# A change to a kernel

A Trainium2 kernel in raw Bass. Each change is traced through the code before it is run; then its result is given, and at the end why.

## The inputs

The reference program's inputs, by name, type and shape:

~~~text
x: float32 [2, 128, 64, 64]
L0_conv_g1: float32 [128]
L0_conv_be1: float32 [128]
L0_conv_g2: float32 [128]
L0_conv_be2: float32 [128]
L0_conv_g3: float32 [128]
L0_conv_be3: float32 [128]
L0_conv_g4: float32 [128]
L0_conv_be4: float32 [128]
L0_conv_qkv_w: float32 [384, 128]
L0_conv_qkv_b: float32 [384]
L0_conv_rpb: float32 [4, 13, 13]
L0_conv_proj_w: float32 [128, 128]
L0_conv_proj_b: float32 [128]
L0_conv_w1: float32 [128, 128]
L0_conv_bl1: float32 [128]
L0_conv_w2: float32 [128, 128]
L0_conv_bl2: float32 [128]
L0_conv_w3: float32 [128, 128]
L0_conv_bl3: float32 [128]
L1_attn_W: float32 [384, 128]
L1_attn_b: float32 [384]
L1_ffn_router_w: float32 [128, 8]
L1_ffn_router_b: float32 [8]
L1_ffn_expert_w: float32 [8, 128, 128]
L1_ffn_expert_b: float32 [8, 128]
~~~

## The kernel

This version passes the check below. Parts that the changes do not touch are left out, as marked.

~~~python
from contextlib import ExitStack
import numpy as np
import concourse.bass as bass
from concourse import mybir
F32 = mybir.dt.float32
BF16 = mybir.dt.bfloat16
ALU = mybir.AluOpType
ACT = mybir.ActivationFunctionType
AX_X = mybir.AxisListType.X
B, C, H, W = 2, 128, 64, 64
TOK = H * W
HEADS, DH, K = 4, 32, 7
GROUPS = 32
NE = 8
P = 128
# ... lines 16 to 18 left out
NK = KR * KC
# ... lines 20 to 24 left out
CHK = CHR * KC
# ... lines 26 to 30 left out
NQ = QR * QC
BLK = 512
BROWS = BLK // W
NBLK = B * TOK // BLK
T = BLK // P
FAR = -1.0e30
VEC = ["g1", "be1", "g2", "be2", "g3", "be3", "g4", "be4", "bq", "bk", "bv", "bp", "bl1", "bl3", "lbq", "lbk", "bl2"]
VI = {n: i for i, n in enumerate(VEC)}
# ... lines 39 to 44 left out
def wait(eng, sem, value):
    if isinstance(value, int) and value <= 0:
        return
    eng.wait_ge(sem, value)
def settle(eng, passed):
    eng.sem_inc(passed, 1)
def build(nc, x, kept, prep, rows, rpb, laT, expw, rw, rb, expb, out):
    ctx = ExitStack()
    with ctx:
        names = {}
        def sb(stack, name, shape, dt=F32):
            return stack.enter_context(nc.sbuf_tensor(name, shape, dt))
        def ps(stack, name, shape=(P, 512), dt=F32):
            return stack.enter_context(nc.psum_tensor(name, list(shape), dt))
        def sem(name):
            assert name not in names
            names[name] = ctx.enter_context(nc.semaphore(name))
            return names[name]
        passed = {n: sem(f"passed_{n}") for n in ("dve", "pool")}
        X = sb(ctx, "X", [P, B, TOK])
        keep = sb(ctx, "keep", [P, len(VEC) + 5 * P])
        vec = keep[:, 0:len(VEC)]
        WP, ident, groupavg, center, causal = (keep[:, len(VEC) + k * P:len(VEC) + (k + 1) * P] for k in range(5))
        halfneg = sb(ctx, "halfneg", [P, 4])
# ... lines 69 to 75 stand in the diff
        W2 = sb(ctx, "W2", [P, P])
        W3 = sb(ctx, "W3", [P, P])
        bias3 = sb(ctx, "bias3", [96, len(BIAS), P], BF16)
        ones3 = sb(ctx, "ones3", [96, P], BF16)
        LW = sb(ctx, "LW", [P, 3, P])
        EW = sb(ctx, "EW", [P, NE * P])
        RW = sb(ctx, "RW", [P, NE])
        RB = sb(ctx, "RB", [P, NE])
        EBX = sb(ctx, "EBX", [T * NE, T, P])
        rank = sb(ctx, "rank", [P, T, NE])
        zero3 = sb(ctx, "zero3", [96, B * (P + 1)], BF16)
# ... lines 87 to 92 stand in the diff
        KEY = sb(attn_mem, "KEY", [P, B, KH, PW])
        WQ = sb(attn_mem, "WQ", [P, P])
        WK = sb(attn_mem, "WK", [P, P])
        WV = sb(attn_mem, "WV", [P, P])
        bq = sb(attn_mem, "bq", [P, 1])
# ... lines 98 to 100 left out
        with ExitStack() as mem:
            prep_in = sb(mem, "prep_in", [P, 7, P])
            wqkv_in, w123_in, wp_in = prep_in[:, 0:3, :], prep_in[:, 3:6, :], prep_in[:, 6, :]
            w1g = sb(mem, "w1g", [P, P])
            w1c = sb(mem, "w1c", [P, P])
            w3g = sb(mem, "w3g", [P, P])
# ... lines 107 to 112 stand in the diff
            bhi = sb(mem, "bhi", [1, 2, len(BIAS), P], BF16)
            bres = sb(mem, "bres", [1, 2, len(BIAS), P])
            stat = sb(mem, "stat", [P, B, 8, 6])
            mv = sb(mem, "mv", [P, B, 2])
# ... lines 117 to 120 left out
            rslot = sb(mem, "rslot", [P, B, BLK])
# ... lines 122 to 126 left out
            yn = sb(mem, "yn", [P, B, BLK])
            TA = [ps(mem, f"TA{i}") for i in range(4)]
            TB = [ps(mem, f"TB{i}") for i in range(B)]
# ... lines 130 to 137 left out
            x_in = [[sem(f"x_in{b}{c}") for c in range(XPARTS)] for b in range(B)]
            kept_in, prep_ready, row_in = sem("kept_in"), sem("prep_ready"), sem("row_in")
            far_set, far_out = sem("far_set"), sem("far_out")
            columns_out, table_out, table_in = sem("columns_out"), sem("table_out"), sem("table_in")
            table_neg, pads_set, const_set = sem("table_neg"), sem("pads_set"), sem("const_set")
            gn_stats, gn_mean, gn_mom, gn_avg, gn_copied = (
                sem(n) for n in ("gn_stats", "gn_mean", "gn_mom", "gn_avg", "gn_copied"))
            gn_sq, gn_var, gn_rstd, gn_done = (sem(n) for n in ("gn_sq", "gn_var", "gn_rstd", "gn_done"))
            w_scaled, prep_cols, prep_mat, cols_done = (sem(n) for n in ("w_scaled", "prep_cols", "prep_mat", "cols_done"))
            w1c_done, prep_bv, bpc_done, prep_rows, rows_done, split_done, wpz_done = (
                sem(n) for n in ("w1c_done", "prep_bv", "bpc_done", "prep_rows", "rows_done", "split_done", "wpz_done"))
            r_ready, r_turned, y_stats, y_mv, y_ve, y_rstd, y_ready, y_turned, y_stored, k_made, k_stored = (
                sem(n) for n in ("r_ready", "r_turned", "y_stats", "y_mv", "y_ve", "y_rstd", "y_ready", "y_turned",
                                 "y_stored", "k_made", "k_stored"))
            y_nb, y_ready2, rest_done, res_done = (sem(n) for n in ("y_nb", "y_ready2", "rest_done", "res_done"))
# ... lines 153 to 161 left out
            def _(sp):
                sp.dma_start(keep[:], kept).then_inc(kept_in, 16)
                sp.dma_start(prep_in[:], prep).then_inc(prep_ready, 16)
                for b in range(B):
                    for c in range(XPARTS):
                        part = slice(c * TOK // XPARTS, (c + 1) * TOK // XPARTS)
                        sp.dma_start(X[:, b, part], x[b][:, part]).then_inc(x_in[b][c], 16)
# ... lines 169 to 174 left out
                for cc, c0 in enumerate((0, QC, W - QC)):
# ... lines 176 to 181 left out
                for rc, r0 in enumerate((0, QR, H - QR)):
# ... lines 183 to 192 left out
            def _(pool):
# ... lines 194 to 209 left out
                nc.gpsimd.tensor_tensor(bres[:, 0], brow[:], bhi[:, 0], ALU.subtract).then_inc(rest_done, 1)
                pool.wait_ge(rest_done, 1)
                pool.wait_ge(split_done, 2)
                nc.gpsimd.tensor_tensor(bres[:, 1], bres[:, 0], bhi[:, 1], ALU.subtract).then_inc(rest_done, 1)
                pool.wait_ge(const_set, 1)
                pool.wait_ge(gn_var, 2)
                nc.gpsimd.tensor_tensor(gn_scale[:], gvar[:], halfneg[:, 0:B], ALU.pow).then_inc(gn_rstd, 1)
# ... lines 217 to 221 left out
                        wait(pool, y_ready, T // 2 * (m - 1))
                        wait(pool, y_ready2, T // 2 * (m - 1))
                        nc.gpsimd.tensor_tensor(trs[:, b, :], tve[:, b, :], halfneg[:], ALU.pow).then_inc(y_rstd, 1)
                def steps(i):
# ... lines 226 to 231 stand in the diff
                nc.gpsimd.memset(minus[:], -1.0).then_inc(preset, 1)
                nc.gpsimd.memset(va[:, :, :, P:P + 1], 1.0).then_inc(preset, 1)
                nc.gpsimd.memset(state[:], 0.0).then_inc(preset, 1)
                for e in range(NE):
                    nc.gpsimd.memset(rank[:, :, e:e + 1], float(NE - e)).then_inc(preset, 1)
            @block.scalar
            def _(act):
# ... lines 239 to 249 left out
                def normalise(i, par, d):
                    j, b = shift(i, par + d)
                    if exists(j):
                        m = B * j + b
                        wait(act, r_turned, m - 1)
                        nc.scalar.activation(rslot[:, b, :], X[:, b, bass.ds(j * BLK, BLK)], ACT.Identity,
                                             bias=gn_bias[:, b:b + 1], scale=gn_scale[:, b:b + 1]).then_inc(r_ready, 1)
# ... lines 257 to 266 left out
                def store_y(i, par):
                    j, b = shift(i, par - 3)
                    if exists(j):
                        m = B * j + b
                        wait(act, y_turned, m + 1)
                        nc.scalar.activation(Y[:, b, bass.ds(j * BROWS + PADT, BROWS), R:R + W],
                                             TB[b][:].rearrange("p (r c) -> p r c", c=W), ACT.Copy).then_inc(y_stored, 1)
                def store_k(i, par):
                    j, b = shift(i, par - 4)
                    if exists(j):
                        m = B * j + b
                        wait(act, k_made, m + 1)
                        nc.scalar.activation(KEY[:, b, bass.ds(j * BROWS + R, BROWS), R:R + W],
# ... lines 280 to 294 left out
            def _(dve):
                dve.wait_ge(kept_in, 16)
                dve.wait_ge(prep_ready, 16)
                def gain(dst, src, g, scale=None):
                    a = (scale, ALU.mult) if scale is not None else (None, ALU.bypass)
                    nc.vector.tensor_scalar(dst, src, vec[:, VI[g]:VI[g] + 1], a[0], ALU.mult, a[1]).then_inc(w_scaled, 1)
# ... lines 301 to 307 left out
                def plus(dst, a, v):
                    nc.vector.tensor_tensor(dst, a, vec[:, VI[v]:VI[v] + 1], ALU.add).then_inc(cols_done, 1)
                nc.vector.tensor_scalar(bq[:], wq_be, vec[:, VI["bq"]:VI["bq"] + 1], -DH ** -0.5, ALU.add,
                                        ALU.mult).then_inc(cols_done, 1)
                plus(bk[:], wk_be, "bk")
                plus(bvc[:], wv_be, "bv")
                plus(b3[:], w3_be, "bl3")
# ... lines 315 to 320 left out
                nc.vector.tensor_tensor(bpc[:], wp_bv, vec[:, VI["bp"]:VI["bp"] + 1], ALU.add).then_inc(bpc_done, 1)
                dve.wait_ge(prep_mat, 2)
                nc.vector.tensor_copy(WPZ[:], wpz_ps).then_inc(wpz_done, 1)
                def moments(b, parts):
                    for part in parts:
                        dve.wait_ge(x_in[b][part], 16)
                        for c in range(part * 8 // XPARTS, (part + 1) * 8 // XPARTS):
                            nc.vector.bn_stats(stat[:, b, c, :], X[:, b, c * 512:(c + 1) * 512]).then_inc(gn_stats, 1)
# ... lines 329 to 332 left out
                nc.vector.tensor_tensor(brow[:, 0, :], rp[:, 0, :], row[:, 0, :], ALU.add).then_inc(rows_done, 1)
# ... lines 334 to 341 left out
                nc.vector.tensor_tensor(gsq[:], mv[:, :, 0], mv[:, :, 0], ALU.mult).then_inc(gn_sq, 1)
                dve.wait_ge(gn_sq, 1)
                nc.vector.tensor_tensor(mom[:, :, 1], gsq[:], mv[:, :, 1], ALU.add).then_inc(gn_mom, 1)
# ... lines 345 to 348 left out
                nc.vector.tensor_tensor(gsq[:], gmom[:, :, 0], gmom[:, :, 0], ALU.mult).then_inc(gn_sq, 1)
                dve.wait_ge(gn_sq, 2)
                nc.vector.scalar_tensor_tensor(gvar[:], gmom[:, :, 1], 1e-5, gsq[:], ALU.add, ALU.subtract).then_inc(gn_var, 2)
                dve.wait_ge(gn_rstd, 1)
                nc.vector.scalar_tensor_tensor(gn_bias[:], gmom[:, :, 0], -1.0, gn_scale[:], ALU.mult, ALU.mult).then_inc(gn_done, 1)
# ... lines 354 to 359 stand in the diff
                        m = B * j + b
                        wait(dve, r_turned, m + 1)
                        wait(dve, y_mv, T * (m - 1))
                        for t in range(T):
# ... lines 364 to 373 left out
                def apply(i, par):
                    j, b = shift(i, par - 2)
                    if exists(j):
# ... lines 377 to 379 left out
                        nc.vector.scalar_tensor_tensor(tnb[:, b, :], tmv[:, b, :, 0], -1.0, trs[:, b, :], ALU.mult,
                                                       ALU.mult).then_inc(y_nb, 1)
                        wait(dve, y_turned, m - 1)
                        for t in range(T // 2):
                            nc.vector.tensor_scalar(yn[:, b, t * P:(t + 1) * P], TA[(par - 2) % 4][:, t * P:(t + 1) * P],
                                                    tmv[:, b, t, 0:1], trs[:, b, t:t + 1], ALU.subtract,
                                                    ALU.mult).then_inc(y_ready, 1)
# ... lines 387 to 392 left out
                nc.vector.tensor_scalar(tab[:], tab[:], -1.0, None, ALU.mult).then_inc(table_neg, 1)
            @block.tensor
            def _(pe):
# ... lines 396 to 422 left out
                def turn_r(i, par):
                    j, b = shift(i, par)
                    if exists(j):
# ... lines 426 to 429 left out
                        for t in range(T):
                            ins = nc.tensor.transpose(TA[par][:, t * P:(t + 1) * P], rslot[:, b, t * P:(t + 1) * P], ident)
                        ins.then_inc(r_turned, 1)
                def turn_y(i, par):
                    j, b = shift(i, par - 2)
                    if exists(j):
# ... lines 436 to 439 left out
                        for t in range(T):
                            ins = nc.tensor.transpose(TB[b][:, t * P:(t + 1) * P], yn[:, b, t * P:(t + 1) * P], ident)
                        ins.then_inc(y_turned, 1)
                def keys(i, par):
                    j, b = shift(i, par - 4)
                    if exists(j):
# ... lines 446 to 448 left out
                        mm(KP[b][:], WK[:], Y[:, b, bass.ds(j * BROWS + PADT, BROWS), R:R + W],
# ... lines 450 to 456 left out
        with ExitStack() as mem:
            ystrip = sb(mem, "ystrip", [P, B, YH, KC])
            tcur = sb(mem, "tcur", [P, B, 3, NK])
            V = sb(mem, "V", [CHK, B, NCH, P])
            S = sb(mem, "S", [P, 2, 2, NK])
# ... lines 462 to 469 left out
            SP = [ps(mem, f"SP{i}") for i in range(2)]
            PP = [ps(mem, f"PP{i}") for i in range(2)]
            OP = [ps(mem, f"OP{i}") for i in range(2)]
            QV = [ps(mem, f"QV{i}") for i in range(2)]
            VG = 3
            VBANK = (1, 1, 0)
            frames_zero = sem("frames_zero")
            strip_ready, table_ready, qv_made, q_ready, v_ready = (
                sem(n) for n in ("strip_ready", "table_ready", "qv_made", "q_ready", "v_ready"))
            s_made, scored, exp_done, rec_done, normed, p_turned, pt_ready, pv_done, attn_stored = (
                sem(n) for n in ("s_made", "scored", "exp_done", "rec_done", "normed", "p_turned", "pt_ready",
# ... lines 481 to 495 left out
            def _(sp):
# ... lines 497 to 499 left out
                sp.dma_start(RB[:], rb.broadcast_to([P, NE])).then_inc(lw_in, 16)
# ... lines 501 to 504 left out
            def _(pool):
                nc.gpsimd.memset(FR[:], 0.0).then_inc(frames_zero, 1)
                def table(i, par, d, rc):
                    s, b, m = strip_at(i, par, d)
                    if exists(s):
# ... lines 510 to 512 left out
                        nc.gpsimd.tensor_copy(tcur[:, b, rc:rc + 1, :], tab[:, bass.ds(cls, 1), rc, :]).then_inc(table_ready, 1)
                def norm(i, par, p, d):
                    s, b, m, pp, g = pair_at(i, par, p, d)
                    if exists(s):
                        wait(pool, rec_done, g + 1)
                        wait(pool, p_turned, g - 1)
                        nc.gpsimd.tensor_tensor(frames[:, pp % 2], E[:, pp % 2],
                                                erec[:, pp % 2, :].unsqueeze(2).broadcast_to([P, 2, NK]),
                                                ALU.mult).then_inc(normed, 1)
# ... lines 522 to 533 left out
            def _(dve):
                def strip(i, par, d):
                    s, b, m = strip_at(i, par, d)
                    if exists(s):
                        wait(dve, qv_made, 4 * (m - 1))
                        nc.vector.tensor_copy(ystrip[:, b], Y[:, b, :, bass.ds(s * QC, KC)]).then_inc(strip_ready, 1)
                def store_q(i, par, d, h):
                    s, b, m = strip_at(i, par, d)
                    if exists(s):
# ... lines 543 to 545 left out
                        nc.vector.tensor_scalar(Q[hs, b, :, h, :], QV[0][hs, :].rearrange("p (t q) -> p t q", q=NQ),
                                                bq[hs, :], None, ALU.add).then_inc(q_ready, 1)
                def score(i, par, p, d):
                    s, b, m, pp, g = pair_at(i, par, p, d)
                    if exists(s):
# ... lines 551 to 554 left out
                        for t in range(2):
                            tile = 2 * pp + t
                            rc = 0 if tile == 0 else 2 if tile == TILES - 1 else 1
                            nc.vector.tensor_tensor_reduce(
                                S[:, pp % 2, t, :], SP[pp % 2][:, t * NK:(t + 1) * NK], tcur[:, b, rc, :], 1.0, 3.0e38,
                                ALU.add, ALU.min, smin[:, pp % 2, t:t + 1]).then_inc(scored, 1)
# ... lines 561 to 584 left out
            def _(act):
# ... lines 586 to 610 left out
                def store_attn(i, par, d):
                    s, b, m = strip_at(i, par, d)
                    if exists(s):
                        wait(act, pv_done, PAIRS * (m + 1))
                        wait(act, strip_ready, m + 3 if not isinstance(m, int) else min(m + 3, NSTRIP))
                        nc.scalar.activation(Y[:, b, PADT:PADT + H, bass.ds(s * QC + R, QC)],
# ... lines 617 to 633 left out
            def _(pe):
# ... lines 635 to 641 left out
                def values(i, par, d, group):
                    s, b, m = strip_at(i, par, d)
                    if exists(s):
# ... lines 645 to 648 left out
                        for c in range(VG):
                            ch = VG * group + c
                            ins = mm(QV[VBANK[group]][0:CHK, c * P:(c + 1) * P],
                                     ystrip[:, b, CHR * ch:CHR * (ch + 1), :].rearrange("p r c -> p (r c)"), WV[:],
                                     start=True, stop=True)
                        ins.then_inc(qv_made, 1)
                def scores(i, par, p, d):
                    s, b, m, pp, g = pair_at(i, par, p, d)
                    if exists(s):
                        wait(pe, q_ready, HEADS * (m + 1))
                        wait(pe, scored, 2 * (g - 1))
                        for t in range(2):
                            tile = 2 * pp + t
                            ins = mm(SP[pp % 2][:, t * NK:(t + 1) * NK],
                                     Q[:, b, tile].rearrange("p h q -> p (h q)"),
                                     KEY[:, b, QR * tile:QR * tile + KR, bass.ds(s * QC, KC)], start=True, stop=True)
                        ins.then_inc(s_made, 1)
                def turn(i, par, p, d):
                    s, b, m, pp, g = pair_at(i, par, p, d)
                    if exists(s):
                        wait(pe, normed, g + 1)
                        wait(pe, pt_ready, g - 1)
                        for c in range(2):
                            for t in range(2):
                                at = (2 * c + t) * P
                                ins = nc.tensor.transpose(PP[pp % 2][0:CHK, at:at + P],
                                                          FR[:, pp % 2, (2 * t + c) * CHK:(2 * t + c + 1) * CHK], ident)
                        ins.then_inc(p_turned, 1)
                def weigh(i, par, p, d):
                    s, b, m, pp, g = pair_at(i, par, p, d)
                    if exists(s):
# ... lines 680 to 683 left out
                        for h in range(HEADS):
                            hs = slice(h * DH, (h + 1) * DH)
                            for c in range(2):
                                ins = mm(OP[b][hs, 2 * NQ * pp:2 * NQ * (pp + 1)], V[:, b, pp + c, hs],
                                         PT[:, pp % 2, c, :, hs], start=c == 0, stop=c == 1, tile_position=(0, h * DH))
                        ins.then_inc(pv_done, 1)
                def steps(i):
                    for par in range(2):
                        for p in range(PAIRS):
                            turn(i, par, p, 0)
# ... lines 694 to 707 left out
        with ExitStack() as mem:
            per = {}
            def counter(name, n=1):
                s = sem(name)
                per[name] = (s, n)
                return s
            def done(eng, name, m, n=None):
                s, each = per[name]
                m = min(m, NBLK - 1) if isinstance(m, int) else m
                wait(eng, s, each * m + (each if n is None else n))
            def two(name, shape=(BLK,)):
                return sb(mem, name, [P, B, *shape])
# ... lines 720 to 727 stand in the diff
            den, rden = two("den", (T,)), two("rden", (T,))
            td, osum = one("td"), one("osum")
            tdT, base, acc, oT = (two(n) for n in ("tdT", "base", "acc", "oT"))
            prod = sb(mem, "prod", [P, 2, 4, P])
            half = sb(mem, "half", [P, 2, 2, P])
            psum4 = two("psum4")
            gate = two("gate", (T, NE))
            gateT = sb(mem, "gateT", [T * NE, B, P])
            lg, is1, w1_, first, lg2, is2, w2_, second, ga, gb = (
                two(n, (T, NE)) for n in ("lg", "is1", "wt1", "first", "lg2", "is2", "wt2", "second", "ga", "gb"))
            top1, best1, top2, best2, gap, e2, dn, g1, g2 = (
                two(n, (T,)) for n in ("top1", "best1", "top2", "best2", "gap", "e2", "dn", "gt1", "gt2"))
            NORMS = {2: "p", 3: "x1", 4: "u", 5: "t0", 6: "t1"}
            bn = {k: two(f"bn{k}", (T, 6)) for k in NORMS}
            mvs = {k: two(f"mvs{k}", (T, 2)) for k in NORMS}
            ve = {k: two(f"ve{k}", (T,)) for k in NORMS}
            rs = {k: two(f"rs{k}", (T,)) for k in NORMS}
            nb = {k: two(f"nb{k}", (T,)) for k in (3, 5, 6)}
            nm = {k: two(f"nm{k}", (T,)) for k in nb}
            G = [ps(mem, f"G{i}") for i in range(5)]
# ... lines 748 to 755 stand in the diff
                                a_made=1, a_masked=1, num_made=T, state_made=T, state_ready=T, den_ready=2, rden_ready=1,
                                t1_ready=T, td_ready=T, td_turned=1, tdT_ready=1, logits_made=1, gated=1, e2_ready=1,
                                gate_steps=18, g_turned=1, gT_ready=1, eb_made=1, moe_made=2 * T, prods=4 * T, sums=2 * T,
                                chain=4 * T, base_ready=1, osum_ready=1, o_turned=1, oT_ready=1).items():
# ... lines 760 to 767 left out
            inc = lambda ins, name: ins.then_inc(per[name][0], 1)
            tile = lambda t: slice(t * P, (t + 1) * P)
            NPAIR = NBLK // B
            LAG = dict(pre=0, a=1, b=2, e=3, c=4, g=5, d=6, h=7, o=8)
# ... lines 772 to 790 left out
            def _(sp):
                def steps(i):
                    for par in range(2):
                        if s := stream(i, par, "o"):
                            j, b, m = s
                            done(sp, "oT_ready", m)
                            sp.dma_start(out[b][:, bass.ds(j * BLK, BLK)], oT[:, b, :]).then_inc(stored[b], 16)
# ... lines 798 to 801 left out
            def _(pool):
                tt = nc.gpsimd.tensor_tensor
                def rstd(k, s, readers):
                    if s:
# ... lines 806 to 808 left out
                        inc(tt(ve[k][:, b, :], mvs[k][:, b, :, 1], eps[:], ALU.add), f"ve{k}")
                        if k in nb:
                            done(pool, f"nb{k}", m - 2)
                            inc(tt(nm[k][:, b, :], mvs[k][:, b, :, 0], minus[:], ALU.mult), f"ve{k}")
                        done(pool, f"ve{k}", m, 1)
                        done(pool, readers, m - 2)
                        inc(tt(rs[k][:, b, :], ve[k][:, b, :], halfneg[:], ALU.pow), f"rs{k}")
                        if k in nb:
                            done(pool, f"rs{k}", m)
                            done(pool, f"ve{k}", m)
                            inc(tt(nb[k][:, b, :], nm[k][:, b, :], rs[k][:, b, :], ALU.mult), f"nb{k}")
                def sums(s, t):
                    if s:
                        j, b, m = s
                        done(pool, "prods", m, 4 * t + 4)
                        inc(tt(half[:, t % 2], prod[:, t % 2, 0:2, :], prod[:, t % 2, 2:4, :], ALU.add), "sums")
                        done(pool, "sums", m, 2 * t + 1)
                        done(pool, "osum_ready", m - 2)
                        inc(tt(psum4[:, b, tile(t)], half[:, t % 2, 0, :], half[:, t % 2, 1, :], ALU.add), "sums")
# ... lines 828 to 846 stand in the diff
                            done(pool, "chain", m)
                            done(pool, "sums", m)
# ... lines 849 to 854 stand in the diff
                copy = lambda dst, src: nc.scalar.activation(dst, src, ACT.Copy)
                def apply(k, s, dst, src, name, reader, tiles=range(T)):
                    if s:
                        j, b, m = s
# ... lines 859 to 863 left out
                def evacuate(s, dst, src, made, name, reader, depth=1):
                    if s:
                        j, b, m = s
                        done(act, made, m)
                        done(act, reader, m - depth)
                        inc(copy(dst[:, b, :], src[:]), name)
# ... lines 870 to 889 left out
                def store_o(s):
                    if s:
# ... lines 892 to 894 left out
                        inc(copy(oT[:, b, :], G[4][:]), "oT_ready")
# ... lines 896 to 901 left out
                def running(s, tiles):
                    if s:
                        j, b, m = s
                        for t in tiles:
                            done(act, "state_made", m, t + 1)
                            done(act, "num_made", m, t)
                            inc(copy(state[:, b, (t + 1) % 2, :], SPS[:, b * (P + 1):(b + 1) * (P + 1)]), "state_ready")
# ... lines 909 to 915 stand in the diff
                        if not over(i, par, "b"):
                            gate_exp(h)
                        running(g, (0,))
                        if over(i, par, "b") and not over(i, par - 1):
                            gate_exp(h)
                        if e:
# ... lines 922 to 925 left out
                            inc(nc.scalar.activation(uT[:, b, :], G[2][:], ACT.Relu, bias=b2[:]), "uT_ready")
# ... lines 927 to 929 left out
                        if h:
# ... lines 931 to 933 left out
                            inc(copy(gateT[:, b, :], M[1][0:T * NE, 0:P]), "gT_ready")
                        apply(5, c, tn, t0, "tn_ready", "tn_turned", (0, 1))
                        running(g, (2,))
                        apply(5, c, tn, t0, "tn_ready", "tn_turned", (2, 3))
                        running(g, (3,))
                        experts(h, 0, expert_banks(i, par, 0)[0])
                        if over(i, par):
# ... lines 941 to 946 stand in the diff
                        features(c, 0, G[0], "q_made", "lbq", eq, rq)
                        if not over(i, par):
                            evacuate(d, tdT, router_bank(i, par), "td_turned", "tdT_ready", "moe_made", depth=2)
                        features(c, 1, G[1], "k_made3", "lbk", ek, rk)
                        apply(6, g, td, t1, "td_ready", "td_turned")
                        experts(h, 2, expert_banks(i, par, 2)[0])
                        if c:
                            j, b, m = c
                            done(act, "v_made", m)
                            done(act, "num_made", m - 2)
                            inc(copy(va[:, b, :, 0:P], G[4][:].rearrange("p (t n) -> p t n", t=T)), "v_stored")
# ... lines 958 to 963 stand in the diff
                tt, stt, ts = nc.vector.tensor_tensor, nc.vector.scalar_tensor_tensor, nc.vector.tensor_scalar
                def stats(k, s, src, made, between=lambda: None):
                    if s:
                        j, b, m = s
# ... lines 968 to 977 left out
                def experts(s, t, bank, between=lambda: None):
# ... lines 979 to 984 left out
                    for e in range(4):
                        if s:
                            if e:
                                done(dve, "chain", m, 4 * t + e)
                            inc(stt(acc[:, b, tile(t)], bank[:, tile(e)], gate[:, b, t, 4 + e:5 + e],
                                    (acc if e else base)[:, b, tile(t)], ALU.mult, ALU.add), "chain")
                        between()
                def gating(s, n, bank=None):
# ... lines 993 to 995 left out
                    wide = lambda v: v[:, b, :].unsqueeze(2).broadcast_to([P, T, NE])
                    def pick(n, logits, top, same, weight, best, chosen):
                        if n == 0:
                            return nc.vector.tensor_reduce(top[:, b, :], logits[:, b], AX_X, ALU.max)
                        if n == 1:
                            return tt(same[:, b], logits[:, b], wide(top), ALU.is_equal)
                        if n == 2:
                            return tt(weight[:, b], same[:, b], rank[:], ALU.mult)
                        if n == 3:
                            return nc.vector.tensor_reduce(best[:, b, :], weight[:, b], AX_X, ALU.max)
                        return tt(chosen[:, b], weight[:, b], wide(best), ALU.is_equal)
                    if n == 0:
# ... lines 1008 to 1010 left out
                        ins = tt(lg[:, b], bank[:, 0:T * NE].rearrange("p (t e) -> p t e", t=T),
                                 RB[:].unsqueeze(1).broadcast_to([P, T, NE]), ALU.add)
                    else:
                        done(dve, "gate_steps", m, n)
                    if 1 <= n <= 5:
                        ins = pick(n - 1, lg, top1, is1, w1_, best1, first)
                    elif n == 6:
                        ins = stt(lg2[:, b], first[:, b], -3.0e38, lg[:, b], ALU.mult, ALU.add)
                    elif 7 <= n <= 11:
                        ins = pick(n - 7, lg2, top2, is2, w2_, best2, second)
                    elif n == 12:
                        ins = tt(gap[:, b, :], top2[:, b, :], top1[:, b, :], ALU.subtract)
                    elif n == 13:
                        done(dve, "e2_ready", m)
                        ins = nc.vector.tensor_scalar_add(dn[:, b, :], e2[:, b, :], 1.0)
                    elif n == 14:
                        ins = nc.vector.reciprocal(g1[:, b, :], dn[:, b, :])
                    elif n == 15:
                        ins = tt(g2[:, b, :], g1[:, b, :], e2[:, b, :], ALU.mult)
                    elif n == 16:
                        ins = tt(ga[:, b], first[:, b], wide(g1), ALU.mult)
                    elif n == 17:
                        ins = tt(gb[:, b], second[:, b], wide(g2), ALU.mult)
                    elif n == 18:
# ... lines 1035 to 1037 left out
                        inc(tt(gate[:, b], ga[:, b], gb[:, b], ALU.add), "gated")
                        return
                    inc(ins, "gate_steps")
                LATE = 13
                def features(s, n, e, r, f):
                    if s:
# ... lines 1044 to 1047 left out
                        inc(stt(f[:, b, :], e[:, b, :], 1.0, r[:, b, :], ALU.min, ALU.add), "f_ready")
                def steps(i):
                    for par in range(2):
                        pre, a, b_, e, c, g, d, h, o = (stream(i, par, n) for n in LAG)
# ... lines 1052 to 1066 left out
                        if b_:
                            j, b, m = b_
                            done(dve, "rT_ready", m)
                            done(dve, "z1_made", m)
                            done(dve, "rs2", m)
                            done(dve, "xn_ready", m - 2)
                            done(dve, "x1b_ready", m - 2)
                        for t in range(T):
                            if b_:
                                inc(stt(x1[:, b, tile(t)], G[1][:, tile(t)], rs[2][:, b, t:t + 1], rT[:, b, tile(t)],
                                        ALU.mult, ALU.add), "x1_ready")
                            late_gate_step()
# ... lines 1079 to 1089 stand in the diff
                            inc(nc.vector.tensor_copy(aslot[:, b, :].rearrange("p (r c) -> p r c", c=W),
                                                      Y[:, b, bass.ds(j * BROWS + PADT, BROWS), R:R + W]), "a_copied")
                        stats(4, e, lambda b, t: G[2][:, tile(t)], "u_turned")
                        if h:
                            j, b, m = h
                            done(dve, "eb_made", m)
                            done(dve, "chain", m - 2)
                            inc(tt(base[:, b, :], t1[:, b, :], M[1][:], ALU.add), "base_ready")
                        if g:
# ... lines 1099 to 1101 left out
                            for half_of, bank in enumerate((G[3], G[4])):
# ... lines 1103 to 1111 left out
                            for t in range(T):
                                bank, at = (G[3], G[4])[t // 2], (t % 2) * (P + 1)
                                inc(stt(t1[:, b, tile(t)], bank[:, at:at + P], rden[:, b, t:t + 1], t0[:, b, tile(t)],
                                        ALU.mult, ALU.add), "t1_ready")
                        experts(h, 0, expert_banks(i, par, 0)[1], early_gate_step)
# ... lines 1117 to 1125 stand in the diff
                            done(dve, "t1_ready", m - 2)
                            for t in range(T):
                                inc(stt(t0[:, b, tile(t)], G[2][:, tile(t)], rs[4][:, b, t:t + 1], x1b[:, b, tile(t)],
                                        ALU.mult, ALU.add), "t0_ready")
                        experts(h, 1, expert_banks(i, par, 1)[1], early_gate_step)
                        stats(5, e, lambda b, t: t0[:, b, tile(t)], "t0_ready")
# ... lines 1132 to 1137 left out
                        if c:
# ... lines 1139 to 1141 left out
                            inc(tt(am[:, b, :].rearrange("p (t n) -> p t n", t=T),
                                   G[1][:].rearrange("p (t n) -> p t n", t=T),
                                   causal.unsqueeze(1).broadcast_to([P, T, P]), ALU.mult), "a_masked")
# ... lines 1145 to 1154 left out
            def _(pe):
                mm, turn = nc.tensor.matmul, nc.tensor.transpose
                def bias(bank, name):
                    mm(bank[:].rearrange("p (t n) -> p t n", t=T), ones3[:],
                       bias3[:, BIAS.index(name)].unsqueeze(1).broadcast_to([96, T, P]), start=True, stop=False,
                       skip_group_check=True)
                def linear(bank, src, b, w, last=True):
                    for t in range(T):
                        ins = mm(bank[:, tile(t)], src[:, b, tile(t)], w, start=False, stop=True, skip_group_check=True)
                    return ins
                def turned(s, bank, src, ready, released, name):
                    if s:
                        j, b, m = s
                        done(pe, ready, m)
                        released(m)
                        for t in range(T):
                            ins = turn(bank[:, tile(t)], src[:, b, tile(t)], ident)
                        inc(ins, name)
                def experts(s, t, banks, spare):
                    if s:
# ... lines 1175 to 1178 left out
                        inc(mm(banks[0][:], tdT[:, b, tile(t)], EW[:, 0:BLK], start=True, stop=True), "moe_made")
                        done(pe, "chain", m, n)
                        done(pe, "base_ready", m)
                        inc(mm(banks[1][:], tdT[:, b, tile(t)], EW[:, BLK:], start=True, stop=True), "moe_made")
                def logits(s, bank):
                    if s:
                        j, b, m = s
                        done(pe, "tdT_ready", m)
                        for t in range(T):
                            ins = mm(bank[:, t * NE:(t + 1) * NE], tdT[:, b, tile(t)], RW[:], start=True, stop=True)
                        inc(ins, "logits_made")
# ... lines 1190 to 1199 left out
                                done(pe, "state_ready", m - 1)
                            inc(mm(SPS[:, mine], kt[:, b, tile(t)], va[:, b, t, :], start=False, stop=True,
                                   skip_group_check=True), "state_made")
                            inc(mm(out, qf[:, b, tile(t)], state[:, b, t % 2, :], start=False, stop=True), "num_made")
# ... lines 1204 to 1215 stand in the diff
                            for name in ("kt_ready", "a_masked", "v_stored", "t0_ready"):
                                done(pe, name, NBLK - 1)
                            done(pe, "gate_steps", d[2] - 1, 1)
                            turned(d, G[0], td, "td_ready", lambda m: None, "td_turned")
                            logits(d, G[0])
                        if g:
                            j, b, m = g
                            done(pe, "kt_ready", m)
# ... lines 1224 to 1227 left out
                        if e:
                            j, b, m = e
                            done(pe, "xnT_ready", m)
                            inc(mm(G[2][:], W2[:], xnT[:, b, :], start=True, stop=True), "z2_made")
                        num(g, (1,))
                        if not over(i, par):
                            turned(o, G[4], osum, "osum_ready", lambda m: done(pe, "v_stored", m + 3), "o_turned")
                        if h:
# ... lines 1236 to 1238 left out
                            inc(turn(M[1][0:T * NE, 0:P], gate[:, b].rearrange("p t e -> p (t e)"), ident), "g_turned")
                        turned(e, G[2], uT, "uT_ready", lambda m: None, "u_turned")
# ... lines 1241 to 1245 left out
                            done(pe, "gT_ready", m)
                            inc(mm(M[1][:], gateT[:, b, :], EBX[:].rearrange("p t n -> p (t n)"), start=True, stop=True),
                                "eb_made")
                        num(g, (3,))
# ... lines 1250 to 1257 stand in the diff
                            for t in range(T):
                                ins = mm(G[2][:, tile(t)], uT[:, b, tile(t)], W3[:], start=True, stop=True)
                            inc(ins, "z3_made")
                        experts(h, 1, expert_banks(i, par, 1), over(i, par))
                        if c:
                            j, b, m = c
                            done(pe, "tnT_ready", m)
                            inc(mm(G[0][:], LW[:, 0, :], tnT[:, b, :], start=True, stop=True), "q_made")
                        if not over(i, par):
# ... lines 1267 to 1273 stand in the diff
                            logits(d, G[3])
                        if c:
                            j, b, m = c
                            done(pe, "t1_ready", m - 1)
                            bias(G[4], "v")
                            inc(linear(G[4], tnT, b, LW[:, 2, :]), "v_made")
                        if a:
                            j, b, m = a
                            done(pe, "a_copied", m)
                            done(pe, "t0_ready", m - 2)
# ... lines 1284 to 1286 left out
                        turned(c, G[0], kf, "f_ready", lambda m: None, "k_turned")
                        if c:
                            j, b, m = c
                            for t in range(T):
                                ins = mm(G[1][:, tile(t)], kf[:, b, tile(t)], qf[:, b, tile(t)], start=True, stop=True)
                            inc(ins, "a_made")
# ... lines 1293 to 1298 stand in the diff
                over_blocks(pe, steps)
def constants():
    eye = np.eye(P, dtype=np.float32)
    group = np.kron(np.eye(GROUPS), np.full((C // GROUPS, C // GROUPS), GROUPS / C)).astype(np.float32)
# ... lines 1303 to 1335 left out
~~~

## The check

Each version is built for the chip and then run in the instruction-level simulator with its race detector on. The run must end, and the outputs must be finite and agree with the reference within bounds. A version can fail by a data race, a semaphore race, a deadlock, NaN or inf, wrong values, a read of memory that it has not written, or a refusal by the build. The simulator fills memory that was never written with NaN and refuses most reads of bytes that still belong to an earlier tile.

## Change 1, to the kernel above

~~~diff
--- before.py
+++ after.py
@@ -69,7 +69,7 @@
         row = sb(ctx, "row", [1, len(ROWS), P])
         gn_scale = sb(ctx, "gn_scale", [P, B])
         gn_bias = sb(ctx, "gn_bias", [P, B])
-        res_bias = sb(ctx, "res_bias", [P, B])
+        wide_in = sb(ctx, "wide_in", [P, 2, B, P])
         b2 = sb(ctx, "b2", [P, 1])
         b3 = sb(ctx, "b3", [P, 1])
         WPZ = sb(ctx, "WPZ", [P, P])
@@ -87,6 +87,7 @@
         va = sb(ctx, "va", [P, B, T, P + 1])
         state = sb(ctx, "state", [P, B, 2, P + 1])
         eps, minus = sb(ctx, "eps", [P, T]), sb(ctx, "minus", [P, T])
+        gn_wide = sem("gn_wide")
         lw_in, ebx_zero, ebx_in, preset = sem("lw_in"), sem("ebx_zero"), sem("ebx_in"), sem("preset")
         Y = sb(ctx, "Y", [P, B, YH, PW])
         attn_mem = ctx.enter_context(ExitStack())
@@ -107,6 +108,8 @@
             far = sb(mem, "far", [P, 3 * NK])
             bvc = sb(mem, "bvc", [P, 1])
             b1 = sb(mem, "b1", [P, 1])
+            res_bias = sb(mem, "res_bias", [P, B])
+            b3s = sb(mem, "b3s", [P, B])
             bpc = sb(mem, "bpc", [P, 1])
             XPARTS = 2
             brow = sb(mem, "brow", [1, len(BIAS), P])
@@ -226,6 +229,10 @@
                     for par in range(4):
                         ln_rstd(i, par)
                 over_quads(pool, steps, 1, 3, 4)
+                pool.wait_ge(res_done, 3)
+                for b in range(B):
+                    for n, column in enumerate((gn_scale, res_bias)):
+                        nc.gpsimd.tensor_copy(wide_in[:, n, b, :], column[:, b:b + 1].broadcast_to([P, P])).then_inc(gn_wide, 1)
                 nc.gpsimd.memset(EBX[:], 0.0).then_inc(ebx_zero, 1)
                 nc.gpsimd.memset(zero3[:], 0.0).then_inc(preset, 1)
                 nc.gpsimd.memset(eps[:], 1e-5).then_inc(preset, 1)
@@ -354,6 +361,9 @@
                 dve.wait_ge(gn_done, 1)
                 dve.wait_ge(cols_done, 6)
                 nc.vector.tensor_tensor(res_bias[:], gn_bias[:], b1[:].broadcast_to([P, B]), ALU.add).then_inc(res_done, 1)
+                nc.vector.tensor_tensor(b3s[:], gn_scale[:], b3[:].broadcast_to([P, B]), ALU.mult).then_inc(res_done, 1)
+                dve.wait_ge(res_done, 2)
+                nc.vector.tensor_tensor(res_bias[:], res_bias[:], b3s[:], ALU.subtract).then_inc(res_done, 1)
                 def stats(i, par):
                     j, b = shift(i, par)
                     if exists(j):
@@ -720,8 +730,8 @@
             def one(name):
                 return sb(mem, name, [P, 1, BLK])[:].broadcast_to([P, B, BLK])
             aslot = two("aslot")
-            rslot2, xslot, rT, xn, xnT, uT, x1b = (
-                one(n) for n in ("rslot2", "xslot", "rT", "xn", "xnT", "uT", "x1b"))
+            xslot, xs, rT, xn, xnT, uT = (one(n) for n in ("xslot", "xs", "rT", "xn", "xnT", "uT"))
+            xT, x1b = two("xT"), two("x1b")
             x1, t0, t1 = two("x1"), two("t0"), two("t1")
             tn, tnT, eq, ek, rq, rk, qf, kf, kt, am = (
                 one(n) for n in ("tn", "tnT", "eq", "ek", "rq", "rk", "qf", "kf", "kt", "am"))
@@ -748,8 +758,10 @@
             M = [ps(mem, f"M{i}") for i in range(2)]
             SPS = ps(mem, "SPS")
             state_zero = sem("state_zero")
+            gn_turned, gn_rows_ready = sem("gn_turned"), sem("gn_rows_ready")
+            gn_rows = sb(mem, "gn_rows", [P, 2, B, P])
             stored = [sem(f"stored{b}") for b in range(B)]
-            for name, n in dict(a_copied=1, r_made=1, x_made=1, rt_made=1, rT_ready=1, z1_made=1, xt_made=1, x1_ready=T, x1b_ready=1,
+            for name, n in dict(a_copied=1, x_made=1, xt_made=1, xT_ready=1, xs_ready=1, rT_ready=1, z1_made=1, x1_ready=T, x1b_ready=1,
                                 xn_ready=T, xn_turned=1, xnT_ready=1, z2_made=1, u_turned=1, uT_ready=1,
                                 z3_made=1, t0_ready=T, p_made=1, tn_ready=T, tn_turned=1, tnT_ready=1, q_made=1,
                                 k_made3=1, v_made=1, e_ready=4, v_stored=1, f_ready=2, k_turned=1, kt_ready=1,
@@ -828,19 +840,29 @@
                 def steps(i):
                     for par in range(2):
                         pre, a, b_, e, c, g, d, h, o = (stream(i, par, n) for n in LAG)
+                        if a:
+                            j, b, m = a
+                            done(pool, "xt_made", m - 1)
+                            inc(tt(xslot[:, b, :], X[:, b, bass.ds(j * BLK, BLK)], b3[:].broadcast_to([P, BLK]), ALU.add),
+                                "x_made")
                         rstd(3, b_, "xn_ready")
                         rstd(4, e, "t0_ready")
                         rstd(6, g, "td_ready")
                         sums(h, 0)
                         rstd(5, e, "tn_ready")
                         sums(h, 1)
-                        if b_:
-                            j, b, m = b_
-                            done(pool, "xt_made", m - 1)
-                            inc(tt(xslot[:, b, :], X[:, b, bass.ds(j * BLK, BLK)], b3[:].broadcast_to([P, BLK]), ALU.add),
-                                "x_made")
                         sums(h, 2)
                         rstd(2, a, "x1_ready")
+                        if a:
+                            j, b, m = a
+                            wide = lambda k: gn_rows[:, k, b:b + 1, :].broadcast_to([P, T, P])
+                            tiled = lambda v: v.rearrange("p (t n) -> p t n", t=T)
+                            done(pool, "xT_ready", m)
+                            done(pool, "rT_ready", m - 1)
+                            inc(tt(tiled(xs[:, b, :]), tiled(xT[:, b, :]), wide(0), ALU.mult), "xs_ready")
+                            done(pool, "xs_ready", m)
+                            done(pool, "x1_ready", m - 1)
+                            inc(tt(tiled(rT[:, b, :]), tiled(xs[:, b, :]), wide(1), ALU.add), "rT_ready")
                         sums(h, 3)
                         if h:
                             j, b, m = h
@@ -849,6 +871,7 @@
                             done(pool, "o_turned", m - 1)
                             inc(tt(osum[:, b, :], acc[:, b, :], psum4[:, b, :], ALU.add), "osum_ready")
                 pool.wait_ge(preset, 5)
+                pool.wait_ge(gn_rows_ready, 1)
                 over_blocks(pool, steps)
             @block.scalar
             def _(act):
@@ -909,7 +932,6 @@
                 def steps(i):
                     for par in range(2):
                         pre, a, b_, e, c, g, d, h, o = (stream(i, par, n) for n in LAG)
-                        evacuate(b_, rT, G[0], "rt_made", "rT_ready", "x1_ready")
                         evacuate(e, xnT, G[2], "xn_turned", "xnT_ready", "z2_made")
                         if over(i, par):
                             evacuate(d, tdT, router_bank(i, par), "td_turned", "tdT_ready", "moe_made", depth=2)
@@ -941,6 +963,7 @@
                             store_o(o)
                         evacuate(c, tnT, G[0], "tn_turned", "tnT_ready", "v_made")
                         apply(3, b_, xn, x1, "xn_ready", "xn_turned")
+                        evacuate(a, xT, G[1], "xt_made", "xT_ready", "x1b_ready", depth=2)
                         experts(h, 1, expert_banks(i, par, 1)[0])
                         if over(i, par):
                             gate_exp(d)
@@ -958,6 +981,8 @@
                         evacuate(c, kt, G[0], "k_turned", "kt_ready", "state_made")
                         experts(h, 3, expert_banks(i, par, 3)[0])
                 act.wait_ge(preset, 5)
+                act.wait_ge(gn_turned, 1)
+                copy(gn_rows[:].rearrange("p k b n -> p (k b n)"), G[4][:]).then_inc(gn_rows_ready, 1)
                 over_blocks(act, steps)
             @block.vector
             def _(dve):
@@ -1079,11 +1104,11 @@
                         stats(3, b_, lambda b, t: x1[:, b, tile(t)], "x1_ready", late_gate_step)
                         while late:
                             late_gate_step()
-                        if a:
-                            j, b, m = a
-                            done(dve, "rt_made", m - 1)
-                            inc(ts(rslot2[:, b, :], X[:, b, bass.ds(j * BLK, BLK)], gn_scale[:, b:b + 1],
-                                   res_bias[:, b:b + 1], ALU.mult, ALU.add), "r_made")
+                        if b_:
+                            j, b, m = b_
+                            done(dve, "xT_ready", m)
+                            done(dve, "t0_ready", m - 2)
+                            inc(tt(x1b[:, b, :], x1[:, b, :], xT[:, b, :], ALU.add), "x1b_ready")
                         if pre:
                             j, b, m = pre
                             done(dve, "z1_made", m - 2)
@@ -1117,9 +1142,6 @@
                         stats(6, g, lambda b, t: t1[:, b, tile(t)], "t1_ready")
                         if e:
                             j, b, m = e
-                            done(dve, "xt_made", m)
-                            done(dve, "t0_ready", m - 1)
-                            inc(tt(x1b[:, b, :], x1[:, b, :], G[1][:], ALU.add), "x1b_ready")
                             done(dve, "z3_made", m)
                             done(dve, "rs4", m)
                             done(dve, "x1b_ready", m)
@@ -1204,12 +1226,12 @@
                 def steps(i):
                     for par in range(2):
                         pre, a, b_, e, c, g, d, h, o = (stream(i, par, n) for n in LAG)
-                        turned(b_, G[0], rslot2, "r_made", lambda m: done(pe, "kt_ready", m - 3), "rt_made")
                         turned(e, G[2], xn, "xn_ready", lambda m: done(pe, "stats2", m + 1), "xn_turned")
                         if b_:
                             j, b, m = b_
                             done(pe, "a_copied", m)
                             done(pe, "a_masked", m - 3)
+                            done(pe, "xT_ready", m)
                             bias(G[1], "z1")
                             inc(linear(G[1], aslot, b, WPZ[:]), "z1_made")
                         if over(i, par) and d:
@@ -1250,8 +1272,8 @@
                         experts(h, 0, expert_banks(i, par, 0), over(i, par))
                         if over(i, par):
                             turned(o, G[4], osum, "osum_ready", lambda m: done(pe, "t1_ready", NBLK - 1), "o_turned")
-                        turned(c, G[0], tn, "tn_ready", lambda m: done(pe, "rT_ready", m + 2), "tn_turned")
-                        turned(e, G[1], xslot, "x_made", lambda m: done(pe, "x1_ready", m + 1), "xt_made")
+                        turned(c, G[0], tn, "tn_ready", lambda m: done(pe, "kt_ready", m - 1), "tn_turned")
+                        turned(a, G[1], xslot, "x_made", lambda m: done(pe, "x1_ready", m - 1), "xt_made")
                         if e:
                             j, b, m = e
                             done(pe, "stats4", m)
@@ -1267,7 +1289,7 @@
                             turned(d, G[3], td, "td_ready", lambda m: done(pe, "t1_ready", m + 1), "td_turned")
                         if c:
                             j, b, m = c
-                            done(pe, "x1b_ready", m + 1)
+                            done(pe, "xT_ready", m + 3)
                             inc(mm(G[1][:], LW[:, 1, :], tnT[:, b, :], start=True, stop=True), "k_made3")
                         experts(h, 2, expert_banks(i, par, 2), over(i, par))
                         if not over(i, par):
@@ -1293,6 +1315,10 @@
                         experts(h, 3, expert_banks(i, par, 3), over(i, par))
                 pe.wait_ge(lw_in, 64)
                 pe.wait_ge(ebx_in, 64)
+                pe.wait_ge(gn_wide, 2 * B)
+                for n in range(2 * B):
+                    ins = turn(G[4][:, tile(n)], wide_in[:, n // B, n % B, :], ident)
+                ins.then_inc(gn_turned, 1)
                 pe.wait_ge(preset, 5)
                 mm(SPS[:, 0:B * (P + 1)], ones3[:], zero3[:], start=True, stop=True).then_inc(state_zero, 1)
                 pe.wait_ge(state_zero, 1)
~~~

### Trace

1. The hunks, in order.
- `res_bias` leaves `ctx`; `wide_in` [P,2,B,P] (2 KiB per partition) enters it.
- Semaphore `gn_wide` is new.
- `res_bias` and `b3s` become first-phase tensors.
- Pool: four copies into `wide_in`, after `res_done` 3.
- DVE: `b3s`, then an in-place subtract on `res_bias`.
- Third phase: `rslot2` goes; `xs` is single, `xT` and `x1b` are double.
- `gn_turned`, `gn_rows_ready` and `gn_rows` are new; `r_made`, `rt_made` go; `xT_ready`, `xs_ready` come.
- Pool: `xslot` is built at stage `a`; `xs` and `rT` are computed there. Pool waits for `gn_rows_ready` before its loop.
- ACT: the `rT` evacuation goes, an `xT` evacuation of `G[1]` comes, and `gn_rows` is copied from `G[4]`.
- DVE: `rslot2` is removed; `x1b` moves from `e` to `b_`.
- PE: the `rslot2` turn into `G[0]` goes; the `xslot` turn into `G[1]` moves from `e` to `a`; several waits change; four turns into `G[4]` precede the loop.

2. Arithmetic. The old residual was X·scale + gn_bias + b1. Now `xslot` is X + b3, `xT` its transpose, and `xs = xT*scale`. `rT` adds gn_bias + b1 − scale·b3. The b3 terms cancel. `x1b = x1 + xT` still gives x1 + X + b3.

3. First-phase column chain. Is `b3s` read before it lands? DVE issues both `res_done` increments, then `dve.wait_ge(res_done, 2)`, which needs both. The subtract is elementwise in place and makes 3. `b3` lies under `cols_done` 6, `gn_scale` under `gn_rstd`. Pool waits `res_done` 3 before its copies, and nothing printed that feeds those DVE lines comes after the pool wait. `res_bias` is read only in this phase now, so its shorter life is enough.

4. Row layout. For n = 0..3 PE turns `wide_in[:, n // B, n % B, :]`: scale b0, scale b1, bias b0, bias b1. Each input row repeats its channel's value, so each output row carries the channels along the free dimension. `"p k b n -> p (k b n)"` is 512 columns in the same order, equal to `G[4]`'s 512 fp32. `wide(0)` is scale and `wide(1)` bias. PE waits `gn_wide` 4 = 2·B. The last turn alone increments; TensorE matmuls complete in program order by the Trainium skill's TensorE page, so one increment covers four.

5. Can PE overwrite `G[4]` before ACT has copied it? Pool waits `gn_rows_ready` before its loop, and no `x_made` comes earlier. The first `c` write to `G[4]` stands behind PE's `done(pe, "tnT_ready", m)`, and `tnT` is descended from `x1`, `rT` and so from pool. `num` and `o` come later still. The SPS matmul is in another bank. Closed by `pool.wait_ge(gn_rows_ready, 1)`.

6. Stage indices at step n: a = n−1, b_ = n−2, e = n−3, c = n−4. First trips: n=1 has a=0; n=2 has a=1, b_=0. A middle trip, n=10: a=9, b_=8, e=7, c=6.
- `G[1]` on PE at n=10: z1(8), after `a_masked` 5 and `xT_ready` 8, both of the previous step.
- turn of `xslot` 9, after `x1_ready` 8, which is DVE's read of z1.
- k(6), after `xT_ready` m+3 = 9, which is ACT's read of the turn.
- Scores of c follow, and `a_masked` 6 gates z1(9) next step.
At n=2 no `c` existed at n=1; z1(0) is still held by `done(pe, "xT_ready", m)`.

7. The drain: n = NBLK+1 has b_ = NBLK−1, no `a`, c = NBLK−3. Now k's `xT_ready` wait clamps to NBLK−1, already met in the step before, and no `turned(a, ...)` waits for `x1_ready`. Can k overwrite z1(NBLK−1) while DVE reads it? Before k, PE passes the `e` block with `done(pe, "stats4", m)`, m = NBLK−2. On DVE, `stats(4, e, ...)` stands after `stats(3, b_, ..., "x1_ready", ...)`, which is handed `x1_ready` as its made condition, and after the `x1b` add that depends on it. So `stats4` implies that the read is over. This closes, though through another wait than in the middle trips.

8. `G[0]`. With the `rslot2` turn gone, `turned(c, G[0], tn, ...)` at c=6 waits `kt_ready` 5, ACT's last read of `G[0]` in the preceding step. In the over steps `turned(d, G[0], ...)` waits `kt_ready` NBLK−1, by which time `c` has ended.

9. Slots.
- `xslot` is single: pool waits `xt_made` m−1.
- `xs` is single: pool waits `rT_ready` m−1, its reader.
- `rT` is single: pool waits `x1_ready` m−1, all T tiles.
- `xT` is double: ACT waits `x1b_ready` m−2. Its other reader is `xs`; `x1b` follows `x1`, which waits `rT_ready`, which follows `xs_ready`. Both reads are covered.
- `x1b` is double: DVE waits `t0_ready` m−2, given in the step before.
- `x1` keeps `x1b_ready` m−2 and `xn_ready` m−2.

10. Same-engine reads. The Vector page of the Trainium skill warns that DRAIN does not make a DVE read after write safe. `x1b` reads `x1` just written; between them `stats(3, ...)` is given "x1_ready" as its made name. Its body is left out, but the whole `x1b` wait list rests on it having waited for all T tiles, and it reads all of them. The e block's `done(dve, "x1b_ready", m)` still covers t0. On pool, `done(pool, "xs_ready", m)` separates `xs` from `rT`.

11. Deadlock at n=10. Pool begins with `x_made` 9, needing `xt_made` 8 of the previous step. PE turns it after `x1_ready` 8; that needs `rT_ready` 8 from the previous step's pool. ACT evacuates `xT` 9 after `apply(3, b_)`, which needs pool's `rstd(3, b_)`, early in this step. Pool then waits through `sums(h, 2)`, whose prods come after PE's experts 2, which follow k, which needs only ACT's `xT` 9. `rstd(2, a)` already stood before `sums(h, 3)`; `rT` 9 needs `xT_ready` 9, `rT_ready` 8 and `x1_ready` 8. No wait returns to the waiting engine. Pool's osum of the preceding step needs `o_turned`, issued no later than its own step or earlier in PE's current step than the turn of `xslot`. Closed.

12. Operands and space. Pool touches only SBUF here (`xT`, `gn_rows`, `wide_in`), so the PSUM ban is not met. The turns are fp32 tiles in one bank; ACT reads PSUM and writes SBUF. Third-phase growth is 12+8−14 = 6 KiB of work tiles, 2 KiB of `gn_rows`, 2 KiB of `wide_in`, less 8 bytes; shapes left out prevent a full sum. In the printed lines no use of `r_made`, `rt_made` or `rslot2` remains.

13. Weighing. No fault was met. The riskiest access is k's write to `G[1]` in the last `b_` step, closed by `done(pe, "stats4", m)` on PE together with DVE's order. What is left is space and unprinted lines. The forecast is a pass.

Verdict before the run: it passes the check (chance of passing: 85 in 100).

### Result

The version passed the check.

## Why change 1 passed

A near version failed with a data race:

~~~text
PsumBankConflict: PSUM bank conflict (core 0): Activation READ(G1) and the earlier PE WRITE(G1) both use PSUM bank 1, partitions 0-31, and nothing orders them: the earlier instruction is PE instruction #2128 and engine Activation is only synchronized with PE instructions through #2118.
Prior Instruction I-9240 :  PE Matmult out=[dt.float32@G1_set+384:[[512, 128], [1, 128]]] in=[dt.float32@WPZ_set:[[128, 128], [1, 128]], dt.float32@aslot_set+384:[[1024, 128], [1, 128]]] start_tensor_calc=False stop_tensor_calc=True tile_size=(128, 128) tile_position=(0, 0)  update:S[z1_made]++1
[cut]
~~~

From that version to this one:

~~~diff
--- before.py
+++ after.py
@@ -1232,4 +1232,5 @@
                             done(pe, "a_copied", m)
                             done(pe, "a_masked", m - 3)
+                            done(pe, "xT_ready", m)
                             bias(G[1], "z1")
                             inc(linear(G[1], aslot, b, WPZ[:]), "z1_made")
~~~

The easiest place to break was the first z1 matmuls after the `xslot` turn in `G[1]`. Step n turns block n−1 into `G[1]` and ACT copies it out with `evacuate(a, xT, G[1], ...)`. In step n+1 PE writes z1 of the same block over it with `bias(G[1], "z1")` and `linear(G[1], aslot, ...)`.

From block 3 on, the previous step's k has already waited `done(pe, "xT_ready", m + 3)`: with c = 5 that is `xT_ready` 8, ahead of z1(8). For blocks 0, 1 and 2 the previous step has no c, and `a_masked` m−3 is negative. Only `done(pe, "xT_ready", m)` then holds z1 back until ACT's copy is done.

The near version lacks exactly that line. Its message names a PE write of z1 to `G1` from `aslot`, at offset 384 (slot 0, last tile), and an Activation read of `G1` that nothing orders with it. PE had reached #2128 while Activation was synchronized only through #2118. The reader is likely the `xT` evacuation of block 0 or 2; the part of the message shown does not name its instruction.

The deciding rule, from the message and the Trainium skill's PSUM page, is that two engines must not use one bank and quadrant unordered. The chip was not run.

The trace in hindsight. The forecast was right. Step 6 decided it: "z1(0) is still held by `done(pe, "xT_ready", m)`" is the line whose absence fails. The step named only block 0; by the same indices blocks 1 and 2 need the line as well, since c first exists at n = 4. Step 13 ranked k's write in the drain as riskiest, whereas the near run broke on z1's write. The pass settles the space doubt of step 12 for the build, and shows no race in the simulated order for steps 7 and 10, which rested partly on the left-out body of `stats`.

To carry over. When a PSUM bank gains a new user one pipeline stage earlier, check the first trips, where a later stage does not yet exist and its wait protects nothing, and find the wait that orders the next writer after the bank's last reader.
